# A change to a kernel

A Trainium2 kernel in raw Bass. Each change is traced through the code before it is run; then its result is given, and at the end why.

## The inputs

The reference program's inputs, by name, type and shape:

~~~text
x: float32 [6250, 160]
src: int32 [100000]
dst: int32 [100000]
edge_attr_10: float32 [100000, 10]
edge_attr_12: float32 [100000, 12]
edge_attr_3: float32 [100000, 3]
edge_attr_4: float32 [100000, 4]
edge_attr_64: float32 [100000, 64]
edge_attr_8: float32 [100000, 8]
node_vec1: float32 [6250, 1]
node_vec1_n2: float32 [6250, 1]
node_vec1_n3: float32 [6250, 1]
L0_gnn_W_sc0: float32 [64, 64]
L0_gnn_W_sc1: float32 [32, 32]
L0_gnn_W_l1_0: float32 [64, 64]
L0_gnn_W_l1_1: float32 [32, 32]
L0_gnn_W_fc1: float32 [12, 100]
L0_gnn_W_fc2: float32 [100, 192]
L0_gnn_W_l2_0: float32 [96, 64]
L0_gnn_W_l2_1: float32 [96, 32]
L1_gnn_Ws_sc_a: float32 [64, 64]
L1_gnn_Wv_sc_a: float32 [32, 32]
L1_gnn_Ws_sc_c: float32 [64, 64]
L1_gnn_Wv_sc_c: float32 [32, 32]
L1_gnn_Ws_l1_a: float32 [64, 64]
L1_gnn_Wv_l1_a: float32 [32, 32]
L1_gnn_Ws_l1_c: float32 [64, 64]
L1_gnn_Wv_l1_c: float32 [32, 32]
L1_gnn_W_fc1: float32 [10, 100]
L1_gnn_W_fc2: float32 [100, 192]
L1_gnn_Ws_l2_a: float32 [96, 96]
L1_gnn_Wv_l2_a: float32 [96, 96]
L1_gnn_Ws_l2_c: float32 [96, 96]
L1_gnn_Wv_l2_c: float32 [96, 96]
L1_gnn_Ws_l3: float32 [96, 64]
L1_gnn_Wv_l3: float32 [96, 32]
L2_gnn_W_skip0: float32 [64, 96]
L2_gnn_W_skip1: float32 [32, 32]
L2_gnn_W_nl0: float32 [64, 64]
L2_gnn_W_nl1: float32 [32, 32]
L2_gnn_W_fc1: float32 [64, 64]
L2_gnn_W_fc2: float32 [64, 224]
L2_gnn_W_out_s: float32 [96, 96]
L2_gnn_W_out_v: float32 [128, 32]
L3_gnn_sc_w0: float32 [64, 64]
L3_gnn_sc_w1: float32 [32, 32]
L3_gnn_lin1_w0: float32 [64, 64]
L3_gnn_lin1_w1: float32 [32, 32]
L3_gnn_fc_w1: float32 [8, 64]
L3_gnn_fc_w2: float32 [64, 192]
L3_gnn_lin2_w0: float32 [96, 64]
L3_gnn_lin2_w1: float32 [96, 32]
L3_gnn_lin3_w: float32 [96, 1]
~~~

## The kernel

This version passes the check below. Parts that the changes do not touch are left out, as marked.

~~~python
from contextlib import ExitStack
import numpy as np
import concourse.bass as bass
from concourse import mybir
F32 = mybir.dt.float32
I32 = mybir.dt.int32
BF16 = mybir.dt.bfloat16
U16 = mybir.dt.uint16
ALU = mybir.AluOpType
ACT = mybir.ActivationFunctionType
N = 6250
E = 100000
D = 160
BN = 123
NB = 51
NPAD = BN * NB
LAST = N - (NB - 1) * BN
EC = 782
EPAD = 128 * EC
NOKEY = NPAD - 1
G = 4
GE = 128 * G
NG = 252
ROWS = EPAD + GE
RA, RB = 36, 72
CHA, CHB = 34, 16
NCHA = EC // CHA
SB0, SB1 = 102, 144
SBU = (1, 1, 1, 1)
NT0 = 49
SLOOP = NT0 * sum(SBU)
assert SB0 + 2 * SLOOP + 2 * SB1 == EC and EC % CHA == 0
BLK, LAG = 4, 10
ND, KT = 13, 3
NBK = -(-NB // BLK)
def chunks(c0, n):
    return [(c, min(CHB, c0 + n - c)) for c in range(c0, c0 + n, CHB)]
BCH = [chunks(0, SB0), chunks(SB0 + SLOOP, SB1), chunks(SB0 + 2 * SLOOP + SB1, SB1)]
BL0 = [SB0, SB0 + SLOOP + SB1]
MAGIC = 12582912.0
C_S, C_X = float(np.sin(np.pi / 8)), float(np.cos(np.pi / 8))
R3 = float(np.sqrt(3.0))
LAYERS = [
    dict(t="A", kf=12, c0=0, hid=100, wn=192, vb=96, ch=128, nch=3, scale=float(1 / np.sqrt(12.0)), fn=ACT.Silu),
    dict(t="A", kf=10, c0=12, hid=100, wn=192, vb=96, ch=128, nch=3, scale=1.0, fn=ACT.Silu),
    dict(t="B", kf=64, c0=0, hid=64, wn=224, vb=128, ch=120, nch=4, scale=1.0, fn=ACT.Relu),
    dict(t="A", kf=8, c0=22, hid=64, wn=192, vb=96, ch=128, nch=3, scale=float(1 / np.sqrt(8.0)), fn=ACT.Silu),
]
YC, SRCC, LOCC = 30, 34, 35
SHC, DSTC, LOCB, POSC = 64, 69, 70, 71
_INS = [
# ... lines 52 to 60 left out
def program(nc, A, out):
    ctx = ExitStack()
    with ctx:
        def sb(name, shape, dt=F32):
            return ctx.enter_context(nc.sbuf_tensor(name, shape, dt))
        def sem(name):
            return ctx.enter_context(nc.semaphore(name))
        TA = nc.dram_tensor("TA", (ROWS, RA), F32).ap()
        TB = nc.dram_tensor("TB", (ROWS, RB), F32).ap()
        PB = nc.dram_tensor("PB", (EPAD, RB - 64), F32).ap()
        HT = nc.dram_tensor("HT", (NPAD, D), F32).ap()
        SC = nc.dram_tensor("SC", (NPAD, 192), F32).ap()
        X = sb("X", [BN, NB, D])
        ACC = sb("ACC", [128, NB * 4 * BN])
        WK = sb("WK", [128, 11736])
        NP = WK[:, 8704:11736]
        PS = ctx.enter_context(nc.psum_tensor("PS", [128, 4096], F32))
# ... lines 78 to 81 left out
        SA, SCC = sb("SA", [BN, NB]), sb("SCC", [BN, NB])
        STT = sb("STT", [BN, NB, 6])
        MV = sb("MV", [BN, NB, 2])
        VE, RS, NM = sb("VE", [BN, NB]), sb("RS", [BN, NB]), sb("NM", [BN, NB])
        ANG, KK, SN, CS = sb("ANG", [BN, NB]), sb("KK", [BN, NB]), sb("SN", [BN, NB]), sb("CS", [BN, NB])
        TI = [sb("TIA", [64, 256], I32), sb("TIB", [64, 256], I32)]
        BKO = [sb("BKOA", [128, 256]), sb("BKOB", [128, 256])]
        NIF = sb("NIF", [1, 1])
        NI = [sb("NIA", [1, 1], I32), sb("NIB", [1, 1], I32)]
        FLG = sb("FLG", [1, 1], I32)
        WS = [sb("WS0", [64, 128]), sb("WS1", [128, 128]), sb("WS2", [64, 160]), sb("WS3", [64, 128])]
        KV = [sb("KV0", [96, 192]), sb("KV1", [96, 2, 192]), sb("KV2", [96, 192]), sb("KV3", [96, 192])]
        F1 = [sb(f"F1_{l}", [p["kf"], p["hid"]]) for l, p in enumerate(LAYERS)]
        FB = [sb(f"FB{l}", [6 * p["kf"], p["hid"]], BF16) if l != 2 else None for l, p in enumerate(LAYERS)]
# ... lines 96 to 103 left out
        OS = [ACC[0:96, 24000 + o:24000 + o + n] for o, n in ((0, 64), (64, 128), (192, 96), (288, 64))]
        OV = [ACC[0:p, 24352 + o:24352 + o + n] for o, n, p in ((0, 32, 96), (32, 64, 96), (96, 32, 128), (128, 32, 96))]
        OS[1], OV[1] = (t.rearrange("p (a n) -> p a n", a=2) for t in (OS[1], OV[1]))
        WO = [sb(f"WO{l}", [p["ch"], p["nch"], (160, 320, 192, 160)[l]]) for l, p in enumerate(LAYERS)]
        L3W = sb("L3W", [96, 1])
        ZERO = sb("ZERO", [128, 1])
        RSC = sb("RSC", [128, 2])
        def wk(a, n, p=128):
            return WK[0:p, a:a + n]
# ... lines 113 to 118 left out
        PX = ACC[:, 0:EC * (RB - 64)].rearrange("p (c f) -> p c f", f=RB - 64)
# ... lines 120 to 125 left out
        LT, ONE = NP[:, 0:128], NP[:, 128:256]
        CNT, INC, OFF = (NP[:, 256 + i * NB:256 + (i + 1) * NB] for i in range(3))
        CF = NP[:, 410:411]
        GI, CMP, BASF = NP[:, 640:896], NP[0:NB, 896:1152], NP[:, 1152:1408]
        GRP, DD, DDB, NGF = NP[0:NB, 411:412], NP[0:NB, 412:413], NP[0:NB, 1408:1536], NP[0:1, 413:414]
        ICC = NP[0:NB, 414:415]
        at = 0
        def take(n, p=128):
            nonlocal at
            v = WK[0:p, at:at + n]
            at += n
            return v
        TT = [take(G * RB) for _ in range(4)]
        GB = [take(G * D).rearrange("p (t f) -> p t f", t=G) for _ in range(2)]
        ET = [take(GE) for _ in range(2)]
        HH = [take(GE) for _ in range(2)]
        OH = [take(G * BN).rearrange("p (t f) -> p t f", t=G) for _ in range(2)]
        MS = [take(G * 480) for _ in range(2)]
# ... lines 144 to 149 left out
        tx = take(G * 96).rearrange("p (t c f) -> p t c f", t=G, c=3)
        assert at <= 11736, at
        twf = tw.rearrange("p t c f -> p (t c f)")
        XS = [twf[:, i * 144:(i + 1) * 144].bitcast(BF16).rearrange("p (t f) -> p t f", t=G) for i in range(4)]
        XR = twf[:, 576:624].rearrange("p (t f) -> p t f", t=G)
        SL = [tx.rearrange("p t c f -> p (t c f)")[:, u * RB:(u + 2) * RB] for u in range(4)]
        stageM = [WK[:, 5464 + i * CHB * RB:5464 + (i + 1) * CHB * RB] for i in range(2)]
        h = [NP[0:BN, i * 160:(i + 1) * 160] for i in range(4)]
        hT = [NP[:, 640 + i * 384:1024 + i * 384].rearrange("p (a n) -> p a n", a=3) for i in range(2)]
        EV = [NP[0:BN, 1408 + i * 352:1760 + i * 352] for i in range(2)]
        SK = [NP[0:BN, 2112 + i * 192:2304 + i * 192] for i in range(2)]
        OUTB = WK[0:BN, 0:NB * D].rearrange("p (j d) -> p j d", j=NB)
        SB = 10
        SK3 = [WK[0:BN, NB * D + i * SB * D:NB * D + (i + 1) * SB * D].rearrange("p (j d) -> p j d", j=SB) for i in range(2)]
        OO = [WK[0:BN, 2432 + i * 192:2624 + i * 192] for i in range(2)]
        SG = [WK[0:BN, 2816 + i * 96:2912 + i * 96] for i in range(2)]
        FP = [WK[0:BN, 3008 + i * 160:3168 + i * 160] for i in range(2)]
        hz = [WK[0:BN, 3328 + i * 320:3648 + i * 320] for i in range(2)]
        RW = [NP[0:96, 1856 + i * 96:1952 + i * 96] for i in range(4)]
        RWT = [NP[0:96, 2368 + i * 96:2464 + i * 96] for i in range(4)]
        RW3s, RW3v = NP[0:96, 2880:2944], NP[0:96, 2944:2976]
        def bank(i, n=512, p=128):
            return PS[0:p, i * 512:i * 512 + n]
        psW = [PS[:, i * 1024:(i + 1) * 1024].rearrange("p (t f) -> p t f", t=G) for i in range(2)]
        psH, psT = bank(4), bank(5)
# ... lines 175 to 178 left out
        psC = [bank(4), bank(5)]
        nT, nR = [bank(4), bank(5)], [bank(6), bank(7)]
        s_key, s_x, s_ld, s_w, s_ws, s_sh = (sem(n) for n in ("s_key", "s_x", "s_ld", "s_w", "s_ws", "s_sh"))
        s_g, s_gm = sem("s_g"), sem("s_gm")
        s_d, s_a, s_p = sem("s_d"), sem("s_a"), sem("s_p")
        s_zf = sem("s_zf")
        s_cn, s_cp, s_pos, s_bk = sem("s_cn"), sem("s_cp"), sem("s_pos"), sem("s_bk")
        s_sq, s_sqd, s_shd = sem("s_sq"), sem("s_sqd"), sem("s_shd")
        s_fl, s_gc, s_gi, s_gd, s_gq, s_rk = (sem(n) for n in ("s_fl", "s_gc", "s_gi", "s_gd", "s_gq", "s_rk"))
        s_nx, s_tb, s_free, s_tab = sem("s_nx"), sem("s_tb"), sem("s_free"), sem("s_tab")
        s_stg, s_prep = [sem("s_stg0"), sem("s_stg1")], sem("s_prep")
        s_ra, s_rb = [sem("s_ra0"), sem("s_ra1")], [sem("s_rb0"), sem("s_rb1")]
        s_bl, s_bs = ([sem(f"{n}{i}") for i in range(4)] for n in ("s_bl", "s_bs"))
        s_px = sem("s_px")
        s_ve, s_sd, s_st = sem("s_ve"), sem("s_sd"), sem("s_st")
        s_h, s_tp, s_ht, s_po, s_ev, s_xn = (sem(n) for n in ("s_h", "s_tp", "s_ht", "s_po", "s_ev", "s_xn"))
        s_hd = [[sem(f"s_hd{l}{i}") for i in range(2)] for l in range(4)]
        s_oo, s_xo, s_wz, s_wo, s_pa, s_ox, s_tl = (sem(n) for n in ("s_oo", "s_xo", "s_wz", "s_wo", "s_pa", "s_ox", "s_tl"))
        s_sk = [[sem(f"s_sk{l}{i}") for i in range(2)] for l in (2, 3)]
        s_o, s_sg, s_hz = sem("s_o"), sem("s_sg"), sem("s_hz")
        s_an, s_sn = sem("s_an"), sem("s_sn")
        s_az, s_le, s_out = sem("s_az"), sem("s_le"), sem("s_out")
        s_sep, s_xp = sem("s_sep"), sem("s_xp")
        s_rt, s_rc = sem("s_rt"), sem("s_rc")
        class Edge:
            def __init__(self, l):
                self.L = [sem(f"e{l}_L{i}") for i in range(4)]
                self.G = [sem(f"e{l}_G{i}") for i in range(2)]
                self.H = [sem(f"e{l}_H{i}") for i in range(2)] if l != 2 else None
                self.T, self.E, self.F1, self.S, self.F2, self.M, self.A, self.V, self.D, self.N = (
                    sem(f"e{l}_{n}") for n in ("T", "E", "F1", "S", "F2", "M", "A", "V", "D", "N"))
        EG = [Edge(l) for l in range(4)]
        block = ctx.enter_context(nc.Block())
        NKEYS = 2
        loads = []
        def kron(l, a, col, W):
            t = KV[l][:, a, :] if l == 1 else KV[l][:, :]
            for c in range(3):
                loads.append((t[32 * c:32 * c + 32, col + 32 * c:col + 32 * c + 32], W))
# ... lines 218 to 241 left out
        for l, p in enumerate(LAYERS):
            ns = 96 if l == 2 else 64
            for a in range(2 if l == 1 else 1):
# ... lines 245 to 248 left out
                for f0, m, col, nn, src in blocks:
                    for k in range(p["nch"]):
                        x0, x1 = max(f0, k * p["ch"]), min(f0 + m, (k + 1) * p["ch"])
                        if x0 < x1:
                            places.append((WO[l][x0 - k * p["ch"]:x1 - k * p["ch"], k, col:col + nn],
                                           src[x0 - f0:x1 - f0, :]))
        def ended(lo, t):
            j = t - 1 if lo == 2 else t
            return j // BLK if 0 <= j < NB and (j % BLK == BLK - 1 or j == NB - 1) else None
        for l in (0, 1, 3):
            nf = LAYERS[l]["kf"]
            for i, k in enumerate((0, 1, 2, 0, 1, 0)):
                places.append((FB[l][nf * i:nf * (i + 1), :], FP3[l][k]))
        def htile(l, j):
            return slice(j * BN, (j + 1) * BN)
        @block.sync
        def _(eng):
            eng.dma_start(keyA, A["keya"].rearrange("(p c) -> p c", p=128)).then_inc(s_key, 16)
            eng.dma_start(nxt, A["keyn"].rearrange("(p c) -> p c", p=128)).then_inc(s_nx, 16)
            eng.dma_start(keyB, A["keyb"].rearrange("(p c) -> p c", p=128)).then_inc(s_key, 16)
            eng.dma_start(X[:, :, :], A["x"].rearrange("(j p) d -> p j d", p=BN)).then_inc(s_x, 16)
            for t, n in ((Z1, "z1"), (Z2, "z2"), (Z3[:, :], "z3")):
                eng.dma_start(t, A[n]).then_inc(s_x, 16)
            eng.wait_ge(s_gm, 2)
            with nc.allow_non_contiguous_dma(reason="small strided weights"):
# ... lines 274 to 287 left out
            eng.wait_ge(s_tb, 1)
            eng.dma_start(PB.rearrange("(p c) f -> p (c f)", p=128), ACC[:, 0:EC * (RB - 64)]).then_inc(s_px, 16)
            eng.wait_ge(s_px, 16)
            ev = A["eb"].rearrange("(p c) f -> p c f", p=128)
            pv = PB.rearrange("(p c) f -> p c f", p=128)
            def rows_b(t, c, m, sm):
                st = t[:, 0:m * RB].rearrange("p (c f) -> p c f", f=RB)
                eng.dma_start(st[:, :, 0:64], ev[:, c:c + m, :] if isinstance(c, int) else ev[:, bass.ds(c, m), :])\
                   .then_inc(sm, 16)
                eng.dma_start(st[:, :, 64:RB], pv[:, c:c + m, :] if isinstance(c, int) else pv[:, bass.ds(c, m), :])\
                   .then_inc(sm, 16)
            for c, m in BCH[0]:
                eng.wait_ge(s_free, k - 1)
# ... lines 301 to 306 left out
            def put(j):
                eng.wait_ge(s_xo, NB * 3 + j + 1)
                r = BN if j < NB - 1 else LAST
                eng.dma_start(out[j * BN:j * BN + r, :], X[0:r, j, :]).then_inc(s_out, 16)
            for l, p in enumerate(LAYERS):
                e, b = EG[l], 0 if p["t"] == "A" else 1
                R, T = (RA, TA) if b == 0 else (RB, TB)
# ... lines 314 to 317 left out
                if l:
                    eng.wait_ge(s_le, l)
                eng.wait_ge(s_bk, NKEYS)
                n = eng.value_load(NI[b][0:1, 0:1], min_val=NT0 + 1, max_val=NG // 4 - 1)
                def load(i, u):
                    eng.wait_ge(e.M, i * 4 + (u + 1))
                    eng.wait_ge(e.N, i * 4 + (u + 1))
                    r = eng.value_load(TI[b][32:33, bass.ds(i * 4 + (u + 1), 1)], min_val=0, max_val=EPAD)
                    eng.dma_start(TT[u][:, 0:G * R], T[bass.ds(r, GE), :].rearrange("(p t) f -> p (t f)", t=G))\
                       .then_inc(e.L[u], 16)
                if l < 2:
                    def slot(i, u):
                        if not isinstance(i, int) or l:
                            eng.wait_ge(s_bs[u], i * (16 * SBU[u]) + 16 * SBU[u] * NT0 * l)
                            eng.sem_inc(s_sep, 1)
                        rows_b(SL[u], i * sum(SBU) + (BL0[l] + sum(SBU[:u])), SBU[u], s_bl[u])
                    for u in range(4):
                        load(0, u)
                    eng.wait_ge(s_xn, NB * (l + 1))
                    for i in range(2):
                        eng.wait_ge(s_hd[l][i], 16 * (NB - NB // 2 if i == 0 else NB // 2))
                    for u in range(4):
                        slot(0, u)
                    with eng.Fori(1, NT0) as i:
                        for u in range(4):
                            load(i, u)
                            if SBU[u]:
                                slot(i, u)
                with eng.Fori(NT0 if l < 2 else 0, n + 1) as i:
                    for u in range(4):
                        load(i, u)
                for u in range(4):
                    eng.wait_ge(e.L[u], n * 16 + 16)
                eng.sem_inc(s_sep, 1)
                if l < 2:
                    eng.wait_ge(s_le, l + 1)
                    for c, m in BCH[l + 1]:
                        eng.wait_ge(s_free, k - 1)
                        rows_b(stageM[k % 2], c, m, s_stg[k % 2])
                        k += 1
                if l == 2:
                    for j in range(NB):
                        eng.wait_ge(s_o if j >= 2 else s_le, j - 1 if j >= 2 else l + 1)
                        eng.dma_start(SK[j % 2], SC[htile(l, j), :]).then_inc(s_sk[0][j % 2], 16)
                if l == 3:
                    eng.sem_inc(s_tl, 1)
                    eng.wait_ge(s_le, 4)
                    for k in range(-(-NB // SB)):
                        if k >= 2:
                            for j in range((k - 2) * SB, (k - 1) * SB):
                                put(j)
                        m = min(SB, NB - k * SB)
                        eng.dma_start(SK3[k % 2][:, 0:m, :],
                                      SC[k * SB * BN:(k * SB + m) * BN, 0:160].rearrange("(j p) d -> p j d", p=BN))\
                           .then_inc(s_sk[1][k % 2], 16)
            for j in range((-(-NB // SB) - 2) * SB, NB):
                put(j)
            eng.wait_ge(s_out, 16 * NB)
        @block.gpsimd
        def _(eng):
# ... lines 378 to 403 left out
            def fill(st, sl):
                eng.tensor_copy(st[:, :, SRCC:SRCC + 1].bitcast(I32), keyB[:, sl].unsqueeze(2)).then_inc(s_prep, 1)
                eng.tensor_scalar(st[:, :, LOCC:LOCC + 1], keyA[:, sl].unsqueeze(2), 1.0, None, ALU.add).then_inc(s_prep, 1)
            def place(T, ps, st, sm):
                for q in range(st.shape[1]):
                    eng.indirect_dma_start(out=T[:, :], out_offset=bass.IndirectOffsetOnAxis(ap=ps(q), axis=0),
                                           in_=st[:, q, :], in_offset=None).then_inc(sm, 16)
            eng.wait_ge(s_key, 32)
            eng.wait_ge(s_fl, 1)
# ... lines 413 to 454 left out
            for l, p in enumerate(LAYERS):
                e, b = EG[l], 0 if p["t"] == "A" else 1
                R, vc = (RA, SRCC) if b == 0 else (RB, DSTC)
                if l == 0:
                    eng.wait_ge(s_bk, NKEYS)
                    eng.wait_ge(s_px, 16)
                    eng.memset(ACC[:, 0:NB * p["nch"] * BN], 0.0).then_inc(s_az, 1)
                elif l <= 2:
                    move(BCH[l], stageM)
                if l == 2:
                    for u in range(4):
                        eng.wait_ge(s_bs[u], 16 * SBU[u] * NT0 * 2)
                    eng.sem_inc(s_tab, 1)
                eng.wait_ge(s_bk, NKEYS)
                n = eng.value_load(NI[b][0:1, 0:1], min_val=NT0 + 1, max_val=NG // 4 - 1)
                m = 32 if l >= 2 else 16
                eng.wait_ge(s_hd[l][0], m * (NB - NB // 2))
                eng.wait_ge(s_hd[l][1], m * (NB // 2))
                def gather(i, u):
                    idx = TT[u][:, 0:G * R].rearrange("p (t f) -> p t f", t=G)
                    eng.wait_ge(e.L[u], i * 16 + 16)
                    eng.wait_ge(e.M, i * 4 + (u + 3))
                    eng.sem_inc(s_sep, 1)
                    for t in range(G):
                        eng.indirect_dma_start(
                            out=GB[u % 2][:, t, :], out_offset=None, in_=HT[:, :],
                            in_offset=bass.IndirectOffsetOnAxis(ap=idx[:, t, vc:vc + 1].bitcast(I32), axis=0))\
                           .then_inc(e.H[u % 2] if l != 2 and t == G - 1 else e.G[u % 2], 16)
                def scatter(i, u):
                    r = SBU[u]
                    st = SL[u][:, 0:r * RB].rearrange("p (c f) -> p c f", f=RB)
                    eng.wait_ge(s_bl[u], i * 32 + (32 * NT0 * l + 32))
                    eng.sem_inc(s_sep, 1)
                    place(TB, lambda q: st[:, q, POSC:POSC + 1].bitcast(I32), st, s_bs[u])
                def pause(i, u):
                    eng.wait_ge(e.G[u % 2], i * 96 + (u // 2 * 48 + 48))
                if l < 2:
                    with eng.Fori(0, NT0) as i:
                        for u in range(4):
                            scatter(i, u)
                            gather(i, u)
                            pause(i, u)
                with eng.Fori(NT0 if l < 2 else 0, n) as i:
                    for u in range(4):
                        gather(i, u)
                        if l != 2:
                            pause(i, u)
        @block.tensor
        def _(eng):
            eng.wait_ge(s_gm, 2)
            eng.wait_ge(s_g, 11)
            eng.wait_ge(s_gm, 4)
            for b in range(NKEYS):
                eng.wait_ge(s_cn, b + 1)
                eng.matmul(psO[0][:, 0:NB], LT, CNT, start=True, stop=True)
                eng.matmul(psO[1][:, 0:NB], ONE, CNT, start=True, stop=True)
                if b == 0:
# ... lines 512 to 528 left out
            def phase(lo, ln):
# ... lines 530 to 546 left out
                def mnode(j):
                    base = ln * NB
                    eng.wait_ge(s_ht, base + j + 1)
                    if base + j >= 2:
                        eng.wait_ge(s_ev, base + j - 1)
                    o = nR[j % 2][0:BN, :]
                    t = hT[j % 2]
# ... lines 554 to 570 left out
                def mout(j):
                    base = lo * NB
                    if j >= 4:
                        if lo == 2:
                            eng.wait_ge(s_o, j - 3)
                        elif lo == 3:
                            eng.wait_ge(s_ox, j - 3)
# ... lines 578 to 580 left out
                    for k in range(nch):
                        m = eng.matmul(psO[j % 4][0:BN, 0:nc_], acc[:, j, k, :], WO[lo][:, k, :],
                                       start=(k == 0), stop=(k == nch - 1))
                    m.then_inc(s_oo, 1)
                if lo is not None:
                    eng.wait_ge(s_wo, 16 * len(places))
# ... lines 587 to 603 left out
            for l, p in enumerate(LAYERS):
# ... lines 605 to 608 left out
                R = RA if b == 0 else RB
                eng.wait_ge(s_xn, base + NB)
                eng.wait_ge(s_ev, base + NB)
                eng.wait_ge(s_bk, NKEYS)
                n = eng.value_load(NI[b][0:1, 0:1], min_val=NT0 + 1, max_val=NG // 4 - 1)
# ... lines 614 to 631 left out
                def edge_f1(i, u, d):
                    q = (u + d) % 2
                    eng.wait_ge(e.E, i * 4 + (u + d + 1))
                    if not (isinstance(i, int) and i * 4 + u + d == 0):
                        eng.wait_ge(e.S, i * 4 + (u + d))
                    eng.sem_inc(s_sep, 1)
                    if l != 2:
                        m = eng.matmul(psH[0:hid, :], FB[l][:, :], ET[q].bitcast(BF16)[0:6 * kf_, 0:GE], start=True, stop=True)
                    else:
                        m = eng.matmul(psH[0:hid, :], F1[l][:, :], ET[q][0:kf_, :], start=True, stop=True)
                    m.then_inc(e.F1, 1)
                def edge_f2(i, u, d):
                    q = (u + d) % 2
                    eng.wait_ge(e.S, i * 4 + (u + d + 1))
                    eng.wait_ge(e.M, i * 4 + (u + d + 3))
                    for t in range(G):
                        m = eng.matmul(psW[q][:, t, 0:wn], HH[q][0:hid, t * 128:(t + 1) * 128], F2[l][:, :],
                                       start=True, stop=True)
                    m.then_inc(e.F2, 1)
                def edge_a(i, u):
                    q = u % 2
                    ms = MS[q][:, 0:G * nm].rearrange("p (t f) -> p t f", t=G)
                    eng.wait_ge(e.M, i * 4 + (u + 5))
                    eng.wait_ge(e.N, i * 4 + (u + 5))
                    eng.wait_ge(e.V, i * 4 + (u + 1))
                    for k in range(nch):
                        for t in range(G):
                            m = eng.matmul(psA[q][0:ch, k * BN:(k + 1) * BN], ms[:, t, k * ch:(k + 1) * ch], OH[q][:, t, :],
                                           start=(t == 0), stop=(t == G - 1))
                    m.then_inc(e.A, 1)
# ... lines 662 to 667 left out
                edge_f2(0, 0, 0)
                eng.wait_ge(s_az, l + 1)
                eng.matmul(psA[1][0:ch, 0:nch * BN], ACC[0:1, 0:ch], ACC[0:1, 0:nch * BN], start=True, stop=True).then_inc(e.A, 1)
                with eng.Fori(0, n) as i:
                    for u in range(4):
# ... lines 673 to 680 left out
                eng.wait_ge(e.S, n * 4 + 2)
                eng.wait_ge(s_le, l + 1)
                phase(l, l + 1 if l < 3 else None)
        @block.scalar
        def _(eng):
# ... lines 686 to 688 left out
            def phase(lo, ln):
                if ln is not None:
                    eng.sem_inc(EG[ln].N, 4)
                def root(k):
                    eng.wait_ge(s_ve, ln * NBK + k + 1)
                    sl = slice(k * BLK, min(NB, (k + 1) * BLK))
                    eng.activation(VE[:, sl], VE[:, sl], ACT.Sqrt).then_inc(s_sd, 1)
                def hid_(j):
                    base = ln * NB
                    eng.wait_ge(s_st, ln * NBK + j // BLK + 1)
                    if ln == 1 and j >= 4:
                        eng.wait_ge(s_hz, j - 3)
                    elif j >= 4:
                        eng.wait_ge(s_tp, base + j - 3)
                    elif ln:
                        eng.wait_ge(s_tp, base)
                        if ln == 2:
                            eng.wait_ge(s_hz, NB)
                    eng.activation(h[j % 4], X[:, j, :], ACT.Relu, bias=NM[:, j:j + 1], scale=RS[:, j:j + 1])\
                       .then_inc(s_h, 1)
                def evac(j):
                    base = ln * NB
                    eng.wait_ge(s_po, base + j + 1)
                    if j >= 2:
                        eng.wait_ge(s_hd[ln][j % 2], (32 if ln >= 2 else 16) * (j // 2))
                    if base + j >= 2:
                        eng.wait_ge(s_xn, base + j - 1)
                    w = 352 if ln == 2 else 320
                    eng.activation(EV[j % 2][:, 0:w], nR[j % 2][0:BN, 0:w], ACT.Copy,
                                   scale=Z1[:, j:j + 1] if ln in (0, 3) else 1.0).then_inc(s_ev, 1)
                def store(j):
                    eng.wait_ge(s_ev, ln * NB + j + 1)
                    eng.dma_start(HT[htile(ln, j), :], EV[j % 2][:, 0:160]).then_inc(s_hd[ln][j % 2], 16)
                    if ln >= 2:
                        k = 192 if ln == 2 else 160
                        eng.dma_start(SC[htile(ln, j), 0:k], EV[j % 2][:, 160:160 + k]).then_inc(s_hd[ln][j % 2], 16)
                def gate(j):
                    eng.wait_ge(s_o, j + 1)
                    if j >= 2:
                        eng.wait_ge(s_xo, 2 * NB + j - 1)
                    eng.activation(SG[j % 2], OO[j % 2][:, 0:96], ACT.Sigmoid).then_inc(s_sg, 1)
                def clear(j):
                    if j == 0:
                        eng.wait_ge(s_wz, 5)
                        if lo == 1:
                            a = NB * LAYERS[1]["nch"] * BN
                            eng.activation(ACC[:, a:], ZERO[:, :].to_broadcast([128, NB * BN]), ACT.Copy)
                    eng.wait_ge(s_oo, lo * NB + j + 1)
                    m = LAYERS[lo]["nch"] * BN
                    x = eng.activation(ACC[:, j * m:(j + 1) * m], ZERO[:, :].to_broadcast([128, m]), ACT.Copy)
                    if j == NB - 1:
                        x.then_inc(s_az, 1)
                def spare(j):
                    eng.wait_ge(s_oo, lo * NB + j + 1)
                    eng.activation(OUTB[:, j, :], psO[j % 4][0:BN, 0:160], ACT.Copy).then_inc(s_ox, 1)
                if lo == 3:
                    eng.wait_ge(s_tl, 1)
                for t in range(NB + (LAG + 1 if ln is not None else 0)):
                    n = t - LAG
                    if lo == 3:
                        spare(t)
                        if t == 11:
                            eng.wait_ge(s_an, 1)
                            eng.activation(SN[:, :], SN[:, :], ACT.Sin).then_inc(s_sn, 1)
                            eng.activation(CS[:, :], CS[:, :], ACT.Sin).then_inc(s_sn, 1)
                    if lo == 2 and 1 <= t <= NB:
                        gate(t - 1)
                    if lo is not None and lo < 3 and 2 <= t < NB + 2:
                        clear(t - 2)
                    if ln is not None:
                        k = ended(lo, t - 1)
                        if k is not None:
                            root(k)
                        if 0 <= n + 3 < NB:
                            hid_(n + 3)
                        if n >= 1:
                            evac(n - 1)
                        if n >= 2:
                            store(n - 2)
                if ln is not None:
                    store(NB - 1)
            phase(None, 0)
            for l, p in enumerate(LAYERS):
                kf_, hid, vb = p["kf"], p["hid"], p["vb"]
                base = l * NB
                e, b = EG[l], 0 if p["t"] == "A" else 1
                eng.wait_ge(s_bk, NKEYS)
                n = eng.value_load(NI[b][0:1, 0:1], min_val=NT0 + 1, max_val=NG // 4 - 1)
                def edge_e(i, u, d):
                    eng.wait_ge(e.T, i * 4 + (u + d + 1))
                    if not (isinstance(i, int) and i * 4 + u + d < 2):
                        eng.wait_ge(e.F1, i * 4 + (u + d - 1))
                    if l != 2:
                        m = eng.activation(ET[(u + d) % 2].bitcast(BF16)[0:6 * kf_, 0:GE], psTb[0:6 * kf_, 0:GE], ACT.Copy)
                    else:
                        m = eng.activation(ET[(u + d) % 2][0:kf_, :], psT[0:kf_, :], ACT.Copy)
                    m.then_inc(e.E, 1)
                def edge_s(i, u, d):
                    eng.wait_ge(e.F1, i * 4 + (u + d + 1))
                    if not (isinstance(i, int) and i * 4 + u + d < 2):
                        eng.wait_ge(e.F2, i * 4 + (u + d - 1))
                    eng.activation(HH[(u + d) % 2][0:hid, :], psH[0:hid, :], p["fn"], scale=p["scale"]).then_inc(e.S, 1)
# ... lines 791 to 794 left out
                def edge_n(i, u):
                    q = u % 2
                    R, y1 = (RB, SHC) if l == 2 else (RA, YC + 1)
                    tb = TT[u][:, 0:G * R].rearrange("p (t f) -> p t f", t=G)
                    m4 = MS[q][:, 0:G * (96 + 3 * vb)].rearrange("p (t f) -> p t f", t=G)
                    eng.wait_ge(e.D, i * (4 * ND) + (u * ND + KT))
                    for t in range(G):
                        for c in range(3):
                            m = eng.activation(m4[:, t, 96 + vb * c:160 + vb * c], tt_[q][:, t, :], ACT.Copy,
                                               scale=tb[:, t, y1 + c:y1 + c + 1])
                    m.then_inc(e.N, 1)
                with eng.Fori(0, n) as i:
                    for u in range(4):
                        edge_n(i, u)
                        edge_e(i, u, 2)
                        edge_s(i, u, 2)
                eng.wait_ge(s_le, l + 1)
                phase(l, l + 1 if l < 3 else None)
        @block.vector
        def _(eng):
            own = 0
            def v(ins):
                nonlocal own
                own += 1
                ins.then_inc(s_d, 1)
                return own
            def w_(k=None):
                eng.wait_ge(s_d, own if k is None else k)
            eng.wait_ge(s_key, 32)
            eng.wait_ge(s_nx, 16)
            v(eng.memset(z16, 0.0))
            def rank(ps, b, sm):
                k = 0
                v_ = 0
                for q in range(NB):
                    t = (cum, kf)[q % 2]
                    eng.tensor_tensor_scan(t, masks[:, q, :], z16, OFF[:, q:q + 1], ALU.add, ALU.add).then_inc(sm, 1)
                    v_ += 1
                    eng.wait_ge(sm, v_)
                    eng.copy_predicated(pos, masks[:, q, :].bitcast(U16), t).then_inc(sm, 1)
                    v_ += 1
                eng.wait_ge(sm, v_)
                eng.tensor_copy(ps, pos).then_inc(s_pos, 1)
            for b, key in enumerate((keyA, keyB)):
# ... lines 839 to 877 left out
                w_()
                eng.tensor_scalar(NI[b][:, :], NIF[:, :], float(NT0 + 1), None, ALU.max).then_inc(s_gd, 1)
                eng.wait_ge(s_gd, b + 1)
                eng.wait_ge(s_gq, b + 1)
# ... lines 882 to 885 left out
                w_()
                eng.tensor_scalar(TI[b][32:33, :], BASF[32:33, :], 0.0, float(EPAD), ALU.max, ALU.min).then_inc(s_bk, 1)
                eng.wait_ge(s_bk, b + 1)
                if b == 0:
# ... lines 890 to 924 left out
            def mul(t, c):
                v(eng.tensor_scalar(t, t, float(c), None, ALU.mult))
# ... lines 927 to 943 left out
            eng.wait_ge(s_rt, 1)
            eng.tensor_copy(NP[0:96, 2368:2752], psN[0][0:96, 0:384]).then_inc(s_rc, 1)
            eng.wait_ge(s_rt, 2)
            for a in range(2):
# ... lines 948 to 966 left out
            def phase(lo, ln):
# ... lines 968 to 971 left out
                def stats(k):
                    js = range(k * BLK, min(NB, (k + 1) * BLK))
                    sl = slice(js[0], js[-1] + 1)
                    if lo is not None:
                        eng.wait_ge(s_xo, lo * NB + js[-1] + 1)
                    for j in js:
                        v(eng.bn_stats(STT[:, j, :], X[:, j, :]))
                    w_()
                    for j in js:
                        v(eng.bn_aggr(MV[:, j, :], STT[:, j, :]))
                    w_()
                    eng.tensor_scalar(VE[:, sl], MV[:, sl, 1], 1e-5, None, ALU.add).then_inc(s_ve, 1)
                def norm(k):
                    sl = slice(k * BLK, min(NB, (k + 1) * BLK))
                    eng.wait_ge(s_sd, ln * NBK + k + 1)
                    v(eng.reciprocal(RS[:, sl], VE[:, sl]))
                    w_()
                    eng.scalar_tensor_tensor(out=NM[:, sl], in0=MV[:, sl, 0], scalar=-1.0, in1=RS[:, sl],
                                             op0=ALU.mult, op1=ALU.mult).then_inc(s_st, 1)
                def hscale(j):
                    eng.wait_ge(s_h, NB + j + 1)
                    if j >= 2:
                        eng.wait_ge(s_tp, NB + j - 1)
                    for c0, m in ((0, 64), (64, 96)):
                        o = hz[j % 2][:, 2 * c0:2 * c0 + 2 * m].rearrange("p (a f) -> p a f", a=2)
                        x = eng.tensor_tensor(o, h[j % 4][:, c0:c0 + m].unsqueeze(1).to_broadcast([BN, 2, m]),
                                              ZZ[:, :, j:j + 1].to_broadcast([BN, 2, m]), ALU.mult)
                    x.then_inc(s_hz, 1)
                def hcopy(j):
                    base = ln * NB
                    eng.wait_ge(s_tp, base + j + 1)
                    if base + j >= 2:
                        eng.wait_ge(s_po, base + j - 1)
                    t, o = hT[j % 2], nT[j % 2].rearrange("p (a n) -> p a n", a=4)
                    r, a = (128, 3) if ln == 1 else (64, 2)
                    eng.tensor_copy(t[0:r, 0, 0:BN], o[0:r, 0, 0:BN])
                    eng.tensor_copy(t[0:96, 1:a, 0:BN], o[0:96, 1:a, 0:BN]).then_inc(s_ht, 1)
                def xnode(j):
                    eng.wait_ge(s_ev, ln * NB + j + 1)
                    if ln < 2:
                        eng.tensor_tensor(X[:, j, :], X[:, j, :], EV[j % 2][:, 160:320], ALU.add).then_inc(s_xn, 1)
                    else:
                        eng.sem_inc(s_xn, 1)
                if lo == 3:
                    eng.wait_ge(s_pa, 1)
                    v(eng.tensor_tensor(ANG[:, :], nT[0][0:BN, 0:NB], Z1, ALU.mult))
                    w_()
                    for T, ph in ((SN, 0.0), (CS, 0.25)):
                        v(eng.tensor_scalar(KK[:, :], ANG[:, :], float(1 / (2 * np.pi)), ph, ALU.mult, ALU.add))
                        w_()
# ... lines 1022 to 1039 left out
                def fin2(j):
                    eng.wait_ge(s_sg, j + 1)
                    o, s, f = OO[j % 2], SG[j % 2], FP[j % 2]
                    v(eng.tensor_tensor(f[:, 0:64], o[:, 0:64], s[:, 0:64], ALU.mult))
                    v(eng.tensor_tensor(f[:, 64:160].rearrange("p (c w) -> p c w", c=3),
                                        o[:, 96:192].rearrange("p (c w) -> p c w", c=3),
                                        s[:, 64:96].unsqueeze(1).to_broadcast([BN, 3, 32]), ALU.mult))
                    w_()
                    eng.tensor_tensor(X[:, j, :], X[:, j, :], f, ALU.add).then_inc(s_xo, 1)
                def xout(j):
                    base = lo * NB
                    if lo < 3:
                        eng.wait_ge(s_oo, base + j + 1)
                    o = psO[j % 4][0:BN, :]
                    if lo == 0:
                        eng.scalar_tensor_tensor(out=X[:, j, :], in0=o[:, 0:160], scalar=Z1[:, j:j + 1], in1=X[:, j, :],
                                                 op0=ALU.mult, op1=ALU.add).then_inc(s_xo, 1)
                    elif lo == 1:
                        v(eng.scalar_tensor_tensor(out=X[:, j, :], in0=o[:, 0:160], scalar=SA[:, j:j + 1], in1=X[:, j, :],
                                                   op0=ALU.mult, op1=ALU.add))
                        w_()
                        eng.scalar_tensor_tensor(out=X[:, j, :], in0=o[:, 160:320], scalar=SCC[:, j:j + 1], in1=X[:, j, :],
                                                 op0=ALU.mult, op1=ALU.add).then_inc(s_xo, 1)
                    elif lo == 2:
                        eng.wait_ge(s_sk[0][j % 2], 16 * (j // 2 + 1))
                        if j >= 2:
                            eng.wait_ge(s_xo, base + j - 1)
                        eng.tensor_tensor(OO[j % 2], o[:, 0:192], SK[j % 2], ALU.add).then_inc(s_o, 1)
                    else:
                        k = j // SB
                        eng.wait_ge(s_sk[1][k % 2], 16 * (k // 2 + 1))
                        eng.wait_ge(s_ox, j + 1)
                        v(eng.scalar_tensor_tensor(out=X[:, j, :], in0=SK3[k % 2][:, j % SB, :], scalar=CS[:, j:j + 1],
                                                   in1=X[:, j, :], op0=ALU.mult, op1=ALU.add))
                        w_()
                        eng.scalar_tensor_tensor(out=X[:, j, :], in0=OUTB[:, j, :], scalar=SN[:, j:j + 1], in1=X[:, j, :],
                                                 op0=ALU.mult, op1=ALU.add).then_inc(s_xo, 1)
                for t in range(NB + (LAG + 1 if ln is not None else 0)):
                    n = t - LAG
                    if lo is not None and t < NB:
                        xout(t)
                    if lo == 2 and 1 <= t <= NB:
                        fin2(t - 1)
                    if ln is not None:
                        if ln == 1 and 0 <= n + 2 < NB:
                            hscale(n + 2)
                        if 0 <= n + 1 < NB:
# ... lines 1087 to 1100 left out
            for l, p in enumerate(LAYERS):
# ... lines 1102 to 1105 left out
                R = RA if b == 0 else RB
                yc, lc = (YC, LOCC) if b == 0 else (SHC, LOCB)
                eng.wait_ge(s_az, l + 1)
                eng.wait_ge(s_bk, NKEYS)
                n = eng.value_load(NI[b][0:1, 0:1], min_val=NT0 + 1, max_val=NG // 4 - 1)
                ch, na = p["ch"], p["nch"] * BN
                acc = ACC[0:ch, 0:NB * na].rearrange("p (j f) -> p j f", j=NB)
                def parts(u):
                    c0, kf = p["c0"], p["kf"]
                    ef = TT[u][:, 0:G * RA].rearrange("p (t f) -> p t f", t=G)[:, :, c0:c0 + kf]
                    x, xr = XS[u], XR[:, :, 0:kf]
                    hh = x[:, :, 0:3 * kf].rearrange("p t (a f) -> p t a f", a=3)
                    mm = x[:, :, 3 * kf:5 * kf].rearrange("p t (a f) -> p t a f", a=2)
                    return (lambda: eng.tensor_copy(hh, ef.unsqueeze(2).to_broadcast([128, G, 3, kf])),
                            lambda: eng.tensor_tensor(xr, ef, x[:, :, 0:kf], ALU.subtract),
                            (lambda: eng.tensor_copy(mm, xr.unsqueeze(2).to_broadcast([128, G, 2, kf])),
                             lambda: eng.tensor_tensor(x[:, :, 5 * kf:6 * kf], xr, x[:, :, 3 * kf:4 * kf], ALU.subtract)))
                if l != 2:
                    eng.wait_ge(s_xn, NB * (l + 1))
                    m = 32 if l >= 2 else 16
                    eng.wait_ge(s_hd[l][0], m * (NB - NB // 2))
                    eng.wait_ge(s_hd[l][1], m * (NB // 2))
                    for u in range(3):
                        eng.wait_ge(e.L[u], 16)
                        x0, x1, x2 = parts(u)
                        for x in (x0, x1) + x2:
                            v(x())
                            w_()
                    eng.sem_inc(s_xp, 1)
                def bucket(i, u):
                    return eng.value_load(TI[b][0:1, bass.ds(i * 4 + u, 1)], min_val=0, max_val=NB - 1)
                def add(i, u, q, j):
                    eng.wait_ge(e.A, i * 4 + (u + 2))
                    eng.tensor_tensor(acc[:, bass.ds(j, 1), :], acc[:, bass.ds(j, 1), :],
                                      psA[q][0:ch, 0:na].unsqueeze(1), ALU.add).then_inc(e.V, 1)
                with eng.Fori(0, n) as i:
                    for u in range(4):
# ... lines 1143 to 1148 left out
                        W = psW[q]
                        done = 0
                        def op(ins):
                            nonlocal done
                            ins.then_inc(e.D, 1)
                            done += 1
                            return done
                        def need(k):
                            eng.wait_ge(e.D, i * (4 * ND) + (u * ND + k))
# ... lines 1158 to 1245 left out
                eng.tensor_tensor(acc[:, bass.ds(j, 1), :], acc[:, bass.ds(j, 1), :],
                                  psA[1][0:ch, 0:na].unsqueeze(1), ALU.add).then_inc(s_le, 1)
                eng.wait_ge(s_le, l + 1)
                phase(l, l + 1 if l < 3 else None)
def kernel(**inputs):
# ... lines 1251 to 1255 left out
    def rows(t, n):
        return _np.concatenate([t, _np.zeros((n - t.shape[0],) + t.shape[1:], t.dtype)])
    def key(t):
        return _np.concatenate([t, _np.full((EPAD - E,), NOKEY, t.dtype)])
    host = dict(a)
    order = _np.concatenate([_np.arange(64), 64 + _np.arange(96).reshape(32, 3).T.ravel()])
# ... lines 1262 to 1273 left out
    for name in _INS:
        t = host[name]
        arrays[f"in_{name}"] = t
        args[name] = nc.dram_tensor(f"in_{name}", t.shape, _mybir.dt.from_np(t.dtype), kind="ExternalInput").ap()
    o = nc.dram_tensor("out_0", (N, D), _mybir.dt.float32, kind="ExternalOutput").ap()
# ... lines 1279 to 1284 left out
~~~

## The check

Each version is built for the chip and then run in the instruction-level simulator with its race detector on. The run must end, and the outputs must be finite and agree with the reference within bounds. A version can fail by a data race, a semaphore race, a deadlock, NaN or inf, wrong values, a read of memory that it has not written, or a refusal by the build. The simulator fills memory that was never written with NaN and refuses most reads of bytes that still belong to an earlier tile.

## Change 1, to the kernel above

~~~diff
--- before.py
+++ after.py
@@ -31,6 +31,7 @@
 SLOOP = NT0 * sum(SBU)
 assert SB0 + 2 * SLOOP + 2 * SB1 == EC and EC % CHA == 0
 BLK, LAG = 4, 10
+NEV, NSK = 5, 4
 ND, KT = 13, 3
 NBK = -(-NB // BLK)
 def chunks(c0, n):
@@ -156,8 +157,11 @@
         stageM = [WK[:, 5464 + i * CHB * RB:5464 + (i + 1) * CHB * RB] for i in range(2)]
         h = [NP[0:BN, i * 160:(i + 1) * 160] for i in range(4)]
         hT = [NP[:, 640 + i * 384:1024 + i * 384].rearrange("p (a n) -> p a n", a=3) for i in range(2)]
-        EV = [NP[0:BN, 1408 + i * 352:1760 + i * 352] for i in range(2)]
-        SK = [NP[0:BN, 2112 + i * 192:2304 + i * 192] for i in range(2)]
+        EV0 = [NP[0:BN, 1408 + i * 320:1728 + i * 320] for i in range(NEV)]
+        EV1 = [WK[0:BN, 1152 + i * 352:1504 + i * 352] for i in range(3)]
+        EV1 += [NP[0:BN, 1408 + i * 352:1760 + i * 352] for i in range(NEV - 3)]
+        EVL = [EV0, EV1, EV1, EV1]
+        SK = [WK[0:BN, 4480 + i * 192:4672 + i * 192] for i in range(NSK)]
         OUTB = WK[0:BN, 0:NB * D].rearrange("p (j d) -> p j d", j=NB)
         SB = 10
         SK3 = [WK[0:BN, NB * D + i * SB * D:NB * D + (i + 1) * SB * D].rearrange("p (j d) -> p j d", j=SB) for i in range(2)]
@@ -192,9 +196,9 @@
         s_px = sem("s_px")
         s_ve, s_sd, s_st = sem("s_ve"), sem("s_sd"), sem("s_st")
         s_h, s_tp, s_ht, s_po, s_ev, s_xn = (sem(n) for n in ("s_h", "s_tp", "s_ht", "s_po", "s_ev", "s_xn"))
-        s_hd = [[sem(f"s_hd{l}{i}") for i in range(2)] for l in range(4)]
+        s_hd = [sem(f"s_hd{i}") for i in range(NEV)]
         s_oo, s_xo, s_wz, s_wo, s_pa, s_ox, s_tl = (sem(n) for n in ("s_oo", "s_xo", "s_wz", "s_wo", "s_pa", "s_ox", "s_tl"))
-        s_sk = [[sem(f"s_sk{l}{i}") for i in range(2)] for l in (2, 3)]
+        s_sk = [[sem(f"s_sk2{i}") for i in range(NSK)], [sem(f"s_sk3{i}") for i in range(2)]]
         s_o, s_sg, s_hz = sem("s_o"), sem("s_sg"), sem("s_hz")
         s_an, s_sn = sem("s_an"), sem("s_sn")
         s_az, s_le, s_out = sem("s_az"), sem("s_le"), sem("s_out")
@@ -261,6 +265,20 @@
                 places.append((FB[l][nf * i:nf * (i + 1), :], FP3[l][k]))
         def htile(l, j):
             return slice(j * BN, (j + 1) * BN)
+        def stored(ln, j):
+            k = j % NEV
+            return 16 * sum((2 if x >= 2 else 1) * sum(1 for y in range(j if x == ln else NB) if y % NEV == k)
+                            for x in range(ln + 1))
+        def all_stored(ln):
+            return [16 * sum((2 if x >= 2 else 1) * sum(1 for y in range(NB) if y % NEV == k) for x in range(ln + 1))
+                    for k in range(NEV)]
+        def store(eng, ln, j):
+            ev, sm = EVL[ln][j % NEV], s_hd[j % NEV]
+            eng.wait_ge(s_ev, ln * NB + j + 1)
+            eng.dma_start(HT[htile(ln, j), :], ev[:, 0:160]).then_inc(sm, 16)
+            if ln >= 2:
+                k = 192 if ln == 2 else 160
+                eng.dma_start(SC[htile(ln, j), 0:k], ev[:, 160:160 + k]).then_inc(sm, 16)
         @block.sync
         def _(eng):
             eng.dma_start(keyA, A["keya"].rearrange("(p c) -> p c", p=128)).then_inc(s_key, 16)
@@ -334,8 +352,8 @@
                     for u in range(4):
                         load(0, u)
                     eng.wait_ge(s_xn, NB * (l + 1))
-                    for i in range(2):
-                        eng.wait_ge(s_hd[l][i], 16 * (NB - NB // 2 if i == 0 else NB // 2))
+                    for k in range(NEV):
+                        eng.wait_ge(s_hd[k], all_stored(l)[k])
                     for u in range(4):
                         slot(0, u)
                     with eng.Fori(1, NT0) as i:
@@ -356,9 +374,12 @@
                         rows_b(stageM[k % 2], c, m, s_stg[k % 2])
                         k += 1
                 if l == 2:
-                    for j in range(NB):
-                        eng.wait_ge(s_o if j >= 2 else s_le, j - 1 if j >= 2 else l + 1)
-                        eng.dma_start(SK[j % 2], SC[htile(l, j), :]).then_inc(s_sk[0][j % 2], 16)
+                    for t in range(NB + LAG + 1):
+                        if t < NB:
+                            eng.wait_ge(s_o if t >= NSK else s_le, t - NSK + 1 if t >= NSK else l + 1)
+                            eng.dma_start(SK[t % NSK], SC[htile(l, t), 0:192]).then_inc(s_sk[0][t % NSK], 16)
+                        if t > LAG:
+                            store(eng, 3, t - LAG - 1)
                 if l == 3:
                     eng.sem_inc(s_tl, 1)
                     eng.wait_ge(s_le, 4)
@@ -467,9 +488,9 @@
                     eng.sem_inc(s_tab, 1)
                 eng.wait_ge(s_bk, NKEYS)
                 n = eng.value_load(NI[b][0:1, 0:1], min_val=NT0 + 1, max_val=NG // 4 - 1)
-                m = 32 if l >= 2 else 16
-                eng.wait_ge(s_hd[l][0], m * (NB - NB // 2))
-                eng.wait_ge(s_hd[l][1], m * (NB // 2))
+                eng.wait_ge(s_xn, NB * (l + 1))
+                for k in range(NEV):
+                    eng.wait_ge(s_hd[k], all_stored(l)[k])
                 def gather(i, u):
                     idx = TT[u][:, 0:G * R].rearrange("p (t f) -> p t f", t=G)
                     eng.wait_ge(e.L[u], i * 16 + 16)
@@ -499,6 +520,12 @@
                         gather(i, u)
                         if l != 2:
                             pause(i, u)
+                if l == 2:
+                    m = p["nch"] * BN
+                    for j in range(NB):
+                        eng.wait_ge(s_oo, l * NB + j + 1)
+                        x = eng.memset(ACC[:, j * m:(j + 1) * m], 0.0)
+                    x.then_inc(s_az, 1)
         @block.tensor
         def _(eng):
             eng.wait_ge(s_gm, 2)
@@ -709,19 +736,13 @@
                 def evac(j):
                     base = ln * NB
                     eng.wait_ge(s_po, base + j + 1)
-                    if j >= 2:
-                        eng.wait_ge(s_hd[ln][j % 2], (32 if ln >= 2 else 16) * (j // 2))
-                    if base + j >= 2:
-                        eng.wait_ge(s_xn, base + j - 1)
+                    if stored(ln, j):
+                        eng.wait_ge(s_hd[j % NEV], stored(ln, j))
+                    if base + max(j - NEV + 1, 0):
+                        eng.wait_ge(s_xn, base + max(j - NEV + 1, 0))
                     w = 352 if ln == 2 else 320
-                    eng.activation(EV[j % 2][:, 0:w], nR[j % 2][0:BN, 0:w], ACT.Copy,
+                    eng.activation(EVL[ln][j % NEV][:, 0:w], nR[j % 2][0:BN, 0:w], ACT.Copy,
                                    scale=Z1[:, j:j + 1] if ln in (0, 3) else 1.0).then_inc(s_ev, 1)
-                def store(j):
-                    eng.wait_ge(s_ev, ln * NB + j + 1)
-                    eng.dma_start(HT[htile(ln, j), :], EV[j % 2][:, 0:160]).then_inc(s_hd[ln][j % 2], 16)
-                    if ln >= 2:
-                        k = 192 if ln == 2 else 160
-                        eng.dma_start(SC[htile(ln, j), 0:k], EV[j % 2][:, 160:160 + k]).then_inc(s_hd[ln][j % 2], 16)
                 def gate(j):
                     eng.wait_ge(s_o, j + 1)
                     if j >= 2:
@@ -753,7 +774,7 @@
                             eng.activation(CS[:, :], CS[:, :], ACT.Sin).then_inc(s_sn, 1)
                     if lo == 2 and 1 <= t <= NB:
                         gate(t - 1)
-                    if lo is not None and lo < 3 and 2 <= t < NB + 2:
+                    if lo in (0, 1) and 2 <= t < NB + 2:
                         clear(t - 2)
                     if ln is not None:
                         k = ended(lo, t - 1)
@@ -763,10 +784,10 @@
                             hid_(n + 3)
                         if n >= 1:
                             evac(n - 1)
-                        if n >= 2:
-                            store(n - 2)
-                if ln is not None:
-                    store(NB - 1)
+                        if n >= 2 and ln < 3:
+                            store(eng, ln, n - 2)
+                if ln is not None and ln < 3:
+                    store(eng, ln, NB - 1)
             phase(None, 0)
             for l, p in enumerate(LAYERS):
                 kf_, hid, vb = p["kf"], p["hid"], p["vb"]
@@ -1009,7 +1030,7 @@
                 def xnode(j):
                     eng.wait_ge(s_ev, ln * NB + j + 1)
                     if ln < 2:
-                        eng.tensor_tensor(X[:, j, :], X[:, j, :], EV[j % 2][:, 160:320], ALU.add).then_inc(s_xn, 1)
+                        eng.tensor_tensor(X[:, j, :], X[:, j, :], EVL[ln][j % NEV][:, 160:320], ALU.add).then_inc(s_xn, 1)
                     else:
                         eng.sem_inc(s_xn, 1)
                 if lo == 3:
@@ -1061,10 +1082,10 @@
                         eng.scalar_tensor_tensor(out=X[:, j, :], in0=o[:, 160:320], scalar=SCC[:, j:j + 1], in1=X[:, j, :],
                                                  op0=ALU.mult, op1=ALU.add).then_inc(s_xo, 1)
                     elif lo == 2:
-                        eng.wait_ge(s_sk[0][j % 2], 16 * (j // 2 + 1))
+                        eng.wait_ge(s_sk[0][j % NSK], 16 * (j // NSK + 1))
                         if j >= 2:
                             eng.wait_ge(s_xo, base + j - 1)
-                        eng.tensor_tensor(OO[j % 2], o[:, 0:192], SK[j % 2], ALU.add).then_inc(s_o, 1)
+                        eng.tensor_tensor(OO[j % 2], o[:, 0:192], SK[j % NSK], ALU.add).then_inc(s_o, 1)
                     else:
                         k = j // SB
                         eng.wait_ge(s_sk[1][k % 2], 16 * (k // 2 + 1))
@@ -1122,9 +1143,8 @@
                              lambda: eng.tensor_tensor(x[:, :, 5 * kf:6 * kf], xr, x[:, :, 3 * kf:4 * kf], ALU.subtract)))
                 if l != 2:
                     eng.wait_ge(s_xn, NB * (l + 1))
-                    m = 32 if l >= 2 else 16
-                    eng.wait_ge(s_hd[l][0], m * (NB - NB // 2))
-                    eng.wait_ge(s_hd[l][1], m * (NB // 2))
+                    for k in range(NEV):
+                        eng.wait_ge(s_hd[k], all_stored(l)[k])
                     for u in range(3):
                         eng.wait_ge(e.L[u], 16)
                         x0, x1, x2 = parts(u)
~~~

### Trace

1. The diff, in order.
 - New constants NEV=5, NSK=4.
 - EV (two slots in NP) becomes EVL: EV0, five 320-wide slots in NP, for layer 0; EV1, three 352-wide slots in WK and two in NP, for layers 1 to 3. SK becomes four slots at WK 4480.
 - s_hd goes from 4x2 semaphores to five cumulative ones; s_sk[0] goes from two to four.
 - Helpers stored, all_stored and store.
 - sync: new s_hd waits; the l==2 loop interleaves SK loads with layer-3 stores.
 - gpsimd: an s_xn wait, five s_hd waits, and the layer-2 ACC clear as memsets.
 - scalar: new evac waits; clear only for lo 0 and 1; no stores for ln 3.
 - vector: xnode, xout and the edge prologue use the new slots and counts.

2. Addresses. TT takes 4*288 = 1152 columns. GB is 1152..2432, ET 2432..3456, HH 3456..4480, OH 4480..5464 (2*492), MS 5464..9304. EV1's WK slots are 1152..2208, inside GB. SK is 4480..5248, inside OH. OO, SG, FP and hz are 2432..3968 and touch neither. EV0 is NP 1408..3008 of 3032; EV1's NP slots are 1408..2112, the old EV range. Nothing grows. Semaphores: 8 to 5 and 4 to 6, one fewer in total.

3. Does EV0 overwrite live data in the first phase? `RW` is NP 1856..2240, `RWT` 2368..2752, RW3s/RW3v 2880..2976. RWT and RW3 are newly covered. The vector engine writes RWT before `s_rt` reaches 2, in its preparation code, ahead of the phase definition. The first evac waits `s_po`, which follows mnode's `s_ht` wait, which follows a vector hcopy later in vector order; tensor matmuls complete in program order, as the Trainium skill's TensorE page states. Reads of RWT and RW3 by those two engines therefore precede evac(0), if their preparation precedes the phase as the printed order suggests. Their exact readers are partly in left-out lines, so a small doubt stays.

4. Slot reuse in evac. `stored(0,5)` is 16: slot 0 has one earlier store. `stored(0,50)` is 160, ten stores at j=0..45. Over a layer slot 0 gets 11 stores and the others 10. `stored(1,0)` is 176, all of layer 0's slot 0. For ln=2 each tile adds 32, and `stored(2,0)` is 352. The wait `base + max(j-4,0)` at j=5 needs one xnode of the layer, that of tile 0, the former owner. Both readers of a slot are covered.

5. Can another increment fill an s_hd wait early? The HT and SC stores of one tile share a semaphore, but every wait asks for all 32. The next store on that slot waits `s_ev`, whose evac waited the earlier full count. The skill's DMA page warns about two DMAs sharing a semaphore when a wait asks for only part; here none does. The change of issuer at layer 3, scalar to sync, goes through the same evac chain, and layer boundaries are ordered by s_le.

6. Layer 0 to 1: EV0 slot 0 (1408..1728) and slots 1 and 2 overlap EV1 slots 3 and 4, yet evac(3) waits only s_hd[3]. gpsimd waited all five semaphores and s_xn 51 before the layer's gathers, and scalar waits `s_le` 1 before phase(0,1). That settles the cross-slot overlap.

7. EV1 against GB. phase(l, l+1) starts on scalar after `s_le`; the vector has consumed gathers 0..n-1 by then, and gpsimd issues none beyond n. In the other direction, gather of layer 1 writes GB while xnode may read EV1[:,160:320]. The added `eng.wait_ge(s_xn, NB * (l + 1))` and `all_stored(l)` cover xnode and store reads. For layer 0, SL loads into tx wait the same s_xn and s_hd on sync, and XS writes wait them on vector; EV0's larger reach is covered too. sync's early TT loads end at 1152, below EV1.

8. SK against OH. The first loads wait `s_le` 3, after the last edge_a products have been added. Load t=4 waits `s_o` 1, so xout(0) has read slot 0. At t=50 it waits 47, xout(46), same slot 2. xout(50) waits `16*(50//4+1)` = 208 on s_sk[0][2], the thirteenth load (2,6,..,50). Layer 3's OH writes come after xout on vector.

9. Does sync's interleaving deadlock? At t=11 sync loads SK 11, then store(3,0) waits `s_ev` 154. evac(0) sits in scalar iteration t=11, behind gate(10), which needs s_o 11, i.e. xout(10): its SK is loaded. The statistics of block 0 need tiles 0..3. Generally store(t-11) needs scalar iteration t, which needs xout(t-1) and older tiles, all with SK loaded; even xout(t) has its load. evac(5) needs store(0), issued at sync t=11, before scalar t=16. The last, t=61, issues store(50); 62 trips agree with the scalar loop. The exact places of mnode in tensor's phase are left out, but nothing printed makes evac(t-11) need xout(t+1).

10. SC is both read as layer 2's skip and rewritten by layer 3. Store(3,0) at t=11 writes tile 0; its SK load was waited by xout(0), X(0) feeds the statistics and hid_(0), and evac(0) follows. Layer 2's SC stores finished before gpsimd's gathers, hence before s_le 3. The slice 0:192 is the full SC width. HT was last gathered before s_le 3 as well.

11. The ACC clear. s_az: gpsimd memset 1, clear lo 0 gives 2, lo 1 gives 3, gpsimd l==2 gives 4, matching layer 3's `l + 1`. m = 4*123 = 492; memset j waits `s_oo` 102+j+1, posted by mout(j)'s last matmul. All 128 partitions are cleared, so layer 3's ch=128 sees zeros. Only the last memset increments: each Q7 core takes instructions in order, and completion needs all eight, so earlier memsets have landed. Could gpsimd's waits hold the phase? The printed phase needs no gpsimd work, and layer 3's gpsimd waits come later. The dropped `s_wz` wait still ran in lo 0.

12. Operand rules: GpSimd memset targets SBUF; scalar moves PSUM to SBUF; xnode's SBUF inputs both start at partition 0. These are legal on the printed lines.

13. Weighing. No fault follows from the printed code. The riskiest access is EV1 inside GB, closed by gpsimd's new s_xn wait with the five s_hd waits; the residual doubt is EV0 over RW3 in hidden preparation lines, and hidden phase order. The forecast is a pass.

Verdict before the run: it passes the check (chance of passing: 82 in 100).

### Result

The version failed with a data race.

~~~text
RaceCondition: Single-core race (core 0)
WRITE(WK) without proper synchronization with prior op WRITE(WK) that updates s_stg0 to 304, but this WRITE only waited on s_stg0 >= 288. Both are SDMA packets (numbered per (queue, engine) ring, over the whole run, in the order their producers registered them): prior is packets on HWDGE queue of SP (qSPDynamicHW) engines 0,1,2,3,4,5,6,7,8,9,10,11,12,13,14,15 (#762 on engine 0); current is packets on HWDGE queue of SP (qSPDynamicHW) engines 0,1,2,3,4,5,6,7,8,9,10,11,12,13,14,15 (#766 on engine 0): same ring (engine 0), but no packet from #762 up to (not including) #766 carries DMB or WB, and a [cut]
Prior Instruction I-617 :  SP DMACopy wait:S[s_free]>=3 out=[dt.float32@WK_set+5464:[[11736, 128], [72, 16], [1, 64]]] in=[dt.float32@in_eb_set+19072:[[50048, 128], [64, 16], [1, 64]]] queue=qSPDynamicHW mode=Copy oob_is_err=True cce_op=AluOpType.bypass single_packet=False ant_dge_precooked=True  update:S[s_stg0]+=16
Current Instruction I-623 :  SP DMACopy wait:S[s_free]>=5 out=[dt.float32@WK_set+5464:[[11736, 128], [72, 16], [1, 64]]] in=[dt.float32@in_eb_set+21120:[[50048, 128], [64, 16], [1, 64]]] queue=qSPDynamicHW mode=Copy oob_is_err=True cce_op=AluOpType.bypass single_packet=False ant_dge_precooked=True  update:S[s_stg0]+=16
~~~

## Trying a fix

The message pairs two `stageM[0]` writes on SP. Their source offsets, 19072/64 = 298 and 21120/64 = 330, are the first and third chunks of `BCH[1]`. Prior I-617 waits `s_free>=3` and current I-623 `s_free>=5`, so `k` was 4 and 6 under `eng.wait_ge(s_free, k - 1)`. The added sync loop `for k in range(NEV):` left 4 in the running chunk counter. Likely it should be 30: 23 A chunks and 7 of `BCH[0]`, matching the 288 on `s_stg0`. The stale waits pass before the slot is free. `BCH[2]` restarts at 4 too, where 39 belongs, changing slot parity. The message's end is cut. A repair must keep the counter, so the added loop takes another name. The gpsimd loop precedes `move`, whose counter is left out and likely similar; it and vector's loop are renamed too.

~~~diff
--- before.py
+++ after.py
@@ -353,6 +353,6 @@
                         load(0, u)
                     eng.wait_ge(s_xn, NB * (l + 1))
-                    for k in range(NEV):
-                        eng.wait_ge(s_hd[k], all_stored(l)[k])
+                    for hk in range(NEV):
+                        eng.wait_ge(s_hd[hk], all_stored(l)[hk])
                     for u in range(4):
                         slot(0, u)
@@ -490,6 +490,6 @@
                 n = eng.value_load(NI[b][0:1, 0:1], min_val=NT0 + 1, max_val=NG // 4 - 1)
                 eng.wait_ge(s_xn, NB * (l + 1))
-                for k in range(NEV):
-                    eng.wait_ge(s_hd[k], all_stored(l)[k])
+                for hk in range(NEV):
+                    eng.wait_ge(s_hd[hk], all_stored(l)[hk])
                 def gather(i, u):
                     idx = TT[u][:, 0:G * R].rearrange("p (t f) -> p t f", t=G)
@@ -1144,6 +1144,6 @@
                 if l != 2:
                     eng.wait_ge(s_xn, NB * (l + 1))
-                    for k in range(NEV):
-                        eng.wait_ge(s_hd[k], all_stored(l)[k])
+                    for hk in range(NEV):
+                        eng.wait_ge(s_hd[hk], all_stored(l)[hk])
                     for u in range(3):
                         eng.wait_ge(e.L[u], 16)
~~~

With `hk` in the added loops, the sync counter keeps its value through both layers, so each `s_free` wait and slot parity is that of the passing kernel. The gpsimd counter is safe if it is also named `k`. No count or address changes. The remaining risk is a second fault hidden by the early stop, in `EV0`, in `EV1` inside `GB`, or in the interleaved layer 3 stores; the recounted waits cover these, so a pass is likely. Chance of passing: 84 in 100.

The patched version passed the check.

The pass confirms that the reused name `k` was the fault, and the patched version was not run on a chip. The patch cures it: the running count sets waits and slots again, and it brings back the waits of the passing kernel, adds no order beyond them and gives up nothing of the change. The count of 30, the fit to 288 and the name of gpsimd's counter were guesses at left-out lines. The gpsimd and vector hunks were not tested alone, so their need is unproven.

## Why change 1 failed

The deciding rules are Python's function scope, seen in the code, and one from the Trainium skill's DMA page: the queue does not order a DMA's write after an earlier DMA's write. A write after an earlier write is ordered by the first one's full completion count, here carried to SP through `s_free`. A target met long before says nothing about the chunk just staged in that slot.

Before the change, the wait loop at this place used `i`. Nothing printed there reassigned `k` between the staging loops.

A chip would be exposed too: rows could be overwritten before being placed in TB. Not run there.

The trace in hindsight. Step 7's ordering claim holds, but it has an omission. It relied on SL loads that "wait the same s_xn and s_hd on sync" and never asked what the variable of that wait loop was. Step 1 had reduced the hunk to "new s_hd waits", dropping the name `k`, and step 9 walked only the l == 2 loop. The assumption was that an added wait can only strengthen order.

The printed lines were enough to catch it: a few lines below the new loop stand `eng.wait_ge(s_free, k - 1)` and `k += 1`, with no fresh assignment between. One hand trip gives `s_free` >= 3 after the seven `BCH[0]` chunks had already passed. Step 13's "No fault follows from the printed code" is therefore false. Its residual doubt about EV0 over RW3 is not borne out in the simulator: the patched version keeps that layout and passes.

To carry over. When a change adds or renames a Python loop in an engine's block, check whether its variable is a counter that later lines of the same function use in wait targets or slot numbers.
